# A change to a kernel

A Trainium2 kernel in raw Bass. Each change is traced through the code before it is run; then its result is given, and at the end why.

## The inputs

From the reference program:

~~~python
kernel_name = 'mk_decoder_postln_d1_seqx_r4_3ec612'
~~~

The reference program's inputs, by name, type and shape:

~~~text
x: float32 [8, 256, 256]
ctx_1024: float32 [8, 256, 256]
L0_attn_w_qkv: float32 [256, 768]
L0_attn_b_qkv: float32 [768]
L0_attn_w_proj: float32 [256, 256]
L0_attn_b_proj: float32 [256]
L0_xattn_Wq: float32 [256, 256]
L0_xattn_Wk: float32 [256, 256]
L0_xattn_Wv: float32 [256, 256]
L0_xattn_gru_wih: float32 [768, 256]
L0_xattn_gru_whh: float32 [768, 256]
L0_xattn_gru_bih: float32 [768]
L0_xattn_gru_bhh: float32 [768]
L0_xattn_slot_norm_w: float32 [256]
L0_xattn_input_norm_w: float32 [256]
L0_ffn_expert_sel: float32 [16, 256]
L0_ffn_keys: float32 [16, 256, 64]
L0_ffn_values: float32 [16, 64, 256]
L0_ffn_route_scale: float32 [1]
~~~

## The kernel

This version passes the check below. Parts that the changes do not touch are left out, as marked.

~~~python
from contextlib import ExitStack
import concourse.bass as bass
from concourse import mybir
F32, F32R, BF16 = mybir.dt.float32, mybir.dt.float32r, mybir.dt.bfloat16
ALU = mybir.AluOpType
ACT = mybir.ActivationFunctionType
AX = mybir.AxisListType
B, T, D = 8, 256, 256
P = 128
H, DH = 16, 16
NT = T // P
NC = D // P
G3 = 3 * D
NE, EH, TOPK = 16, 64, 4
NH = NE * EH // P
# ... lines 16 to 19 left out
HI, LO = 0, 1
PASSES = ((HI, HI), (HI, LO), (LO, HI))
HI_FIRST = ((HI, HI), (LO, HI), (HI, LO))
# ... lines 23 to 26 left out
CROSS_LINKS = UNITS * 3 + 2 * 2
EXPERT_LINKS = 2 * 11
def head(n):
    pair = 4 * (n // 2 % 2) + n // 4
# ... lines 31 to 38 stand in the diff
            return where.enter_context(nc.sbuf_tensor(name, shape, dt))
        def sem(name):
            return stack.enter_context(nc.semaphore(name))
        events = []
        passed = sem("passed")
        def event(name, per, step=1):
            events.append((sem(name), per * step))
            return events[-1][0]
        ident = sb("ident", [P, P])
# ... lines 48 to 52 left out
        wqkv_hl = sb("wqkv_hl", [P, 2, NC, G3], F32R)
        wproj_hl = sb("wproj_hl", [P, 2, NC, D], F32R)
        qk_w_hl = sb("qk_w_hl", [P, 2, NC, D], F32R)
        v_w_hl = sb("v_w_hl", [P, 2, NC, G3], F32R)
        whhT_hl = sb("whhT_hl", [P, 2, NC, G3], F32R)
# ... lines 58 to 87 stand in the diff
        xT_hl = sb("xT_hl", [P, 2, NC, T], F32R, where=s1)
        q_hl = sb("q_hl", [P, 2, NC, T], F32R, where=s1)
# ... lines 90 to 98 stand in the diff
        row_sum = sb("row_sum", [P, 2, NT, H], where=s1)
        inv_sum = sb("inv_sum", [P, NT, H], where=s1)
        inv_wide = sb("inv_wide", [P, NT, D], where=s1)
        inv_bc = sb("inv_bc", [P, NC, T], where=s1)
        yn = sb("yn", [P, NC, T], where=s1)
        y_hl = sb("y_hl", [P, 2, NC, T], F32R, where=s1)
        u1 = sb("u1", [P, NT, D], where=s1)
        stats1 = sb("stats1", [P, NT, 6], where=s1)
        mv1 = sb("mv1", [P, NT, 2], where=s1)
# ... lines 108 to 111 left out
        c_in = sb("c_in", [P, 2, NT, D], where=s2)
# ... lines 113 to 161 left out
        bank = [stack.enter_context(nc.psum_tensor(f"bank{n}", [P, 512], F32)) for n in range(8)]
        def halves(b):
            return bank[b][:, :].rearrange("p (a n) -> p a n", a=2)
        w_in = [sem(f"w_in{n}") for n in range(6)]
        consts = sem("consts")
        prep_mm = sem("prep_mm")
        prep_out = sem("prep_out")
        prep_act = sem("prep_act")
        prep_pool = sem("prep_pool")
        prep_dve = sem("prep_dve")
        done = [sem(f"phase_done{n}") for n in range(3)]
# ... lines 173 to 190 left out
        c_arr = [event(f"c_arr{j}", 1, 16) for j in range(2)]
# ... lines 192 to 225 left out
        for step in range(H + 2):
# ... lines 227 to 231 left out
        for name, n in ATTN_ORDER:
# ... lines 233 to 238 left out
            else:
                b, signal = {"xT": (0, xT_lo), "q": (1, q_lo), "k": (2, k_lo), "v": (0, v_ok),
# ... lines 241 to 267 left out
        for name, n in EXPERT_ORDER:
            b, signal, per = {"tT": (n, tT_lo, 2), "lg": (2, lg_ok, 2), "lT": (0, lx_ok, 2), "gT": (1 - n, gT_lo, 2),
                              "h": (4 + n % 2, h_relu, 8), "gb": (6 + n % 2, h_ok, 8), "o": (2 + n, u3_ok, 2)}[name]
            jobs3.append(((name, n), b, signal, per, n + 1 + (per if name == "tT" else 0)))
        def bank_free(jobs, i, key, final=False):
# ... lines 273 to 276 left out
            _, _, signal, per, k = before[-1] if before else last
# ... lines 278 to 283 left out
        def transpose4(pe, b, src):
            for c in range(2):
                for t in range(2):
                    mm = pe.transpose(halves(b)[:, c, t * P:(t + 1) * P], src(t, c), ident[:, :])
            return mm
        VG_ROWS = (((0, 2, 0),), ((0, 1, 0), (1, 1, 1)), ((0, 2, 1),))
        def f32(ap):
            return ap.bitcast(F32)
# ... lines 292 to 326 stand in the diff
                    sp.sem_inc(passed, 1)
                    sp.wait_ge(xr_ok, due(2, i, j + 1))
                    sp.sem_inc(passed, 1)
                    sp.dma_start(x_in[:, j, :, :], x[(i + 1) * 2 + j, :, :].rearrange("(t p) d -> p t d", p=P)).then_inc(x_arr[j], 16)
                def operands(n):
                    j = n % 2
                    sp.wait_ge(k_lo, due(2, i, n + 1))
                    sp.sem_inc(passed, 1)
                    sp.wait_ge(q_set, due(2, i, n + 1))
                    sp.sem_inc(passed, 1)
                    for strip in range(4):
                        sp.wait_ge(s_mm, due(32, i, 16 * (n - 1) + 4 * (strip + 1)))
                        sp.sem_inc(passed, 1)
                        rows_in = slice(32 * strip, 32 * strip + 32)
                        for quad, part in enumerate((HI, LO, HI)):
                            sp.dma_start(f32(k_op[32 * quad:32 * quad + 32, :, :]).rearrange("p (c s) t -> p c s t", s=4)[:, :, strip, :],
                                         f32(k_hl[rows_in, j, part, :, :])).then_inc(ops_in[strip], 16)
                        for quad, part in enumerate((HI, HI, LO)):
                            sp.dma_start(f32(q_op[32 * quad:32 * quad + 32, :, :, :]).rearrange("p (c s) e t -> p c s (e t)", s=4)[:, :, strip, :],
                                         f32(q_sep[rows_in, j, part, :, :, :]).rearrange("p c e t -> p c (e t)")
                                         ).then_inc(ops_in[strip], 16)
                if not last:
                    load(0)
                if not first:
# ... lines 351 to 358 stand in the diff
            sp.wait_ge(done[1], 4)
            with sp.Fori(0, PAIRS) as i:
                for j in range(2):
                    sp.wait_ge(cT_mm, due(2, i, j + 1, back=1))
# ... lines 363 to 369 stand in the diff
                    sp.wait_ge(y_ok, due(2, i, j + 1))
                    sp.sem_inc(passed, 1)
                    sp.dma_start(out[i * 2 + j, :, :].rearrange("(t p) d -> p t d", p=P), y_out[:, j, :, :]).then_inc(stored[j], 16)
# ... lines 373 to 375 left out
        def _(pool):
            pool.memset(ident[:, :], 0.0).then_inc(consts, 1)
            pool.memset(mask32[:, :], 0.0).then_inc(consts, 1)
            pool.wait_ge(consts, 2)
            pool.affine_select(out=ident[:, :], in_=ident[:, :], compare_op=ALU.not_equal, fill=1.0,
# ... lines 381 to 384 left out
            pool.tensor_copy(ident16[:, :], ident[:, :]).then_inc(consts, 1)
            for e in range(2):
                pool.tensor_copy(mask16[:, e, :], mask32[:, :]).then_inc(consts, 1)
# ... lines 388 to 401 stand in the diff
            def attention(i, first=False, last=False):
                def residual(j):
                    pool.wait_ge(x_arr[j], due(1, i, 2, step=16))
                    pool.wait_ge(u1_ok, due(2, i, j + 1))
                    for t in range(NT):
                        r = pool.tensor_tensor(xr[:, j, t, :], x_in[:, j, t, :], bp_row[:, :], ALU.add)
                    r.then_inc(xr_ok, 1)
                def values(n):
                    pool.wait_ge(v_ok, due(2, i, n + 1))
                    pool.wait_ge(pv_mm, due(32, i, 16 * n))
                    pool.sem_inc(passed, 1)
# ... lines 413 to 420 left out
                def heads_lo(j):
                    pool.wait_ge(y_hi, due(2, i, j + 1))
                    pool.tensor_tensor(y_hl[:, LO, :, :], yn[:, :, :], f32(y_hl[:, HI, :, :]), ALU.subtract).then_inc(y_lo, 1)
                if not first:
                    values(1)
# ... lines 426 to 429 left out
                if not first:
                    heads_lo(1)
                    rstd(i, var1, rstd1, std1, 2, 1)
                if not last:
# ... lines 434 to 439 stand in the diff
            pool.drain().then_inc(done[1], 1)
            pool.wait_ge(done[1], 4)
            def cross(i, first=False, last=False):
# ... lines 443 to 446 left out
                def next_slots_lo(j):
                    pool.wait_ge(sl_hi, due(6, i, 6 + j + 1))
                    pool.wait_ge(sl_ok, due(8, i, 8 + j + 1))
                    pool.tensor_tensor(slots_hl[:, j, LO, :, :], slots[:, j, :, :],
                                       f32(slots_hl[:, j, HI, :, :]), ALU.subtract).then_inc(sl_lo, 1)
# ... lines 452 to 455 left out
                def attn_lo(u):
                    j = u % 2
                    pool.wait_ge(at_hi, due(UNITS, i, u + 1))
                    pool.tensor_tensor(attn_hl[:, j, LO, :, :], attn[:, j, :, :],
                                                    f32(attn_hl[:, j, HI, :, :]), ALU.subtract).then_inc(at_lo, 1)
                if first:
                    context_scale()
                for u in range(0 if first else UNITS):
# ... lines 464 to 466 left out
                    if u < UNITS - 2:
                        j = u % 2
                        pool.wait_ge(sl_hi, due(6, i, 2 + u + 1))
                        pool.tensor_tensor(slots_hl[:, j, LO, :, :], slots[:, j, :, :],
                                                        f32(slots_hl[:, j, HI, :, :]), ALU.subtract).then_inc(sl_lo, 1)
# ... lines 472 to 486 left out
            pool.drain().then_inc(done[2], 1)
            pool.wait_ge(done[2], 4)
            pool.memset(spread32[:, :, :], 0.0).then_inc(consts, 1)
            pool.memset(f32(gateT_hl[:, :, :]), 0.0).then_inc(consts, 1)
            pool.memset(prb[:, :, NE:], -1.0).then_inc(consts, 1)
            pool.wait_ge(consts, 13)
            for n, off in enumerate((0, 32)):
                rows = spread32[off:off + 32, :, :].rearrange("p c (e m) -> p (c e) m", e=2)
                pool.affine_select(out=rows, in_=rows, compare_op=ALU.not_equal, fill=1.0, base=0,
                                   pattern=[[-1, NE], [0, EH]], channel_multiplier=1).then_inc(consts, 1)
            pool.wait_ge(consts, 15)
            pool.tensor_copy(spread[:, :, :], spread32[:, :, :]).then_inc(consts, 1)
            with pool.Fori(0, PAIRS) as i:
                for j in range(2):
                    for g in range(4):
                        n = 4 * j + g
                        pool.wait_ge(h_hi, due(8, i, n + 1))
                        pool.tensor_tensor(hid_hl[:, j, LO, 2 * g:2 * g + 2, :], hid[:, g, :, :],
                                                       f32(hid_hl[:, j, HI, 2 * g:2 * g + 2, :]), ALU.subtract).then_inc(h_lo, 1)
                for j in range(2):
                    rstd(i, var3, rstd3, std3, j + 1, j)
        @block.scalar
# ... lines 509 to 543 stand in the diff
                    act.wait_ge(v_mm, due(2, i, n))
                    copy(xT_hl[:, HI, :, :], halves(0)).then_inc(xT_hi, 1)
                def queries_hi(n):
                    act.wait_ge(q_mm, due(2, i, n + 1))
                    act.wait_ge(q_set, due(2, i, n))
                    for c in range(NC):
                        r = act.activation(q_hl[:, HI, c, :], halves(1)[:, c, :], ACT.Identity, bias=bq_col[:, c:c + 1])
# ... lines 551 to 558 left out
                def scale_heads(j):
                    act.wait_ge(ib_mm, due(2, i, j + 1))
                    copy(inv_bc[:, :, :], halves(1)).then_inc(ib_ok, 1)
                def heads_hi(j):
                    act.wait_ge(yn_ok, due(2, i, j + 1))
                    copy(y_hl[:, HI, :, :], yn[:, :, :]).then_inc(y_hi, 1)
                def text_out(j):
                    act.wait_ge(x1T_mm, due(2, i, j + 1))
                    copy(x1T[:, :, bass.ds(i * (2 * T) + j * T, T)], halves(1)).then_inc(x1T_ok, 1)
                def exps(step):
                    j, hp = step // 8, step % 8
                    for qt in range(NT):
                        lo, size = (0, P) if qt == 0 else (P, 2 * P)
# ... lines 572 to 578 left out
                def probs_out(step):
# ... lines 580 to 582 left out
                    copy(probT[:, n % 4, :], bank[7][:, 0:SQ]).then_inc(pT_odd, 1)
# ... lines 584 to 612 left out
                    keys_hi(2)
                if i is not FIRST:
                    steps(16, 17)
                    scale_heads(1)
# ... lines 617 to 622 stand in the diff
            act.drain().then_inc(done[1], 1)
            act.wait_ge(done[1], 4)
            def context_squares(r):
                for j in range(2):
                    act.wait_ge(c_arr[j], due(1, r, 2, step=16))
                    for t in range(NT):
                        ins = act.activation(junk[:, j, t, :], c_in[:, j, t, :], ACT.Square, accum_out=c_ss[:, j, t:t + 1])
                    ins.then_inc(c_sq, 1)
            def text_hi(r, j):
                act.wait_ge(cT_mm, due(2, r, 2 + j + 1))
                act.wait_ge(vg_mm, due(6, r, 6 + 3 * j))
                copy(cT_hl[:, HI, :, :], halves(BANK2["cT", j])).then_inc(cT_hi, 1)
# ... lines 635 to 647 left out
            def cross(i, first=False, last=False):
                def next_slots_hi(j):
                    act.wait_ge(hn_mm, due(UNITS, i, 5 + j))
                    copy(slots_hl[:, j, HI, :, :], x1T[:, :, bass.ds((i + 1) * (2 * T) + j * T, T)]).then_inc(sl_hi, 1)
# ... lines 652 to 656 left out
                def scale(u):
                    act.wait_ge(rb_mm, due(UNITS, i, u + 1))
                    copy(rs_bc[:, u % 2, :], bank[1][:, 0:T]).then_inc(rb_ok, 1)
# ... lines 660 to 666 left out
                def attn_hi(u):
                    j = u % 2
                    act.wait_ge(at_ok, due(UNITS, i, u + 1))
                    copy(attn_hl[:, j, HI, :, :], attn[:, j, :, :]).then_inc(at_hi, 1)
# ... lines 671 to 736 left out
            def experts(i, last):
# ... lines 738 to 756 left out
                def hidden_hi(n):
# ... lines 758 to 760 left out
                    copy(hid_hl[:, j, HI, 2 * g:2 * g + 2, :], hid[:, g, :, :]).then_inc(h_hi, 1)
# ... lines 762 to 792 left out
        def _(dve):
            def sub_hi(dst, src, hi):
                return dve.tensor_tensor(dst, src, f32(hi), ALU.subtract)
            prep = [0]
            def step(ins):
                ins.then_inc(prep_dve, 1)
                prep[0] += 1
                dve.wait_ge(prep_dve, prep[0])
            dve.wait_ge(prep_act, 1)
            step(dve.scalar_tensor_tensor(wqkv_hl[:, LO, :, 0:D], st_qkv[:, :, 0:D], float(DH) ** -0.5,
                                          f32(wqkv_hl[:, HI, :, 0:D]), ALU.mult, ALU.subtract))
# ... lines 804 to 838 stand in the diff
                ins.then_inc(chain, 1)
                dve.wait_ge(chain, i * per + next_link())
                dve.sem_inc(passed, 1)
                for t in range(NT):
# ... lines 843 to 845 left out
                dve.tensor_scalar(std[:, 0, :], mv[:, :, 1], LN_EPS, None, ALU.add).then_inc(var, 1)
# ... lines 847 to 854 left out
            def attention(i, last=False):
                links[0] = 0
                def text_lo(n):
                    dve.wait_ge(xT_hi, due(2, i, n + 1))
                    sub_hi(xT_hl[:, LO, :, :], halves(0), xT_hl[:, HI, :, :]).then_inc(xT_lo, 1)
# ... lines 860 to 904 left out
                def heads(j):
                    dve.wait_ge(ib_ok, due(2, i, j + 1))
                    dve.wait_ge(pv_mm, due(32, i, 16 * (j + 1)))
                    dve.tensor_tensor(yn[:, :, :], halves(3), inv_bc[:, :, :], ALU.mult).then_inc(yn_ok, 1)
                def residual(j):
                    dve.wait_ge(pr_mm, due(2, i, j + 1))
                    dve.wait_ge(xr_ok, due(2, i, j + 1))
                    dve.tensor_tensor(u1[:, :, :], halves(2), xr[:, j, :, :], ALU.add).then_inc(u1_ok, 1)
# ... lines 913 to 955 left out
                    values_out(2)
                if i is not FIRST:
                    residual(1)
# ... lines 959 to 964 stand in the diff
            dve.drain().then_inc(done[1], 1)
            dve.wait_ge(done[1], 4)
            def context_mean(r):
                for j in range(2):
                    dve.wait_ge(c_sq, due(2, r, 2 + j + 1))
                    dve.tensor_scalar(c_ms[:, j, :], c_ss[:, j, :], 1.0 / D, RMS_EPS, ALU.mult, ALU.add).then_inc(c_mean, 1)
            def text_lo(r, j):
                dve.wait_ge(cT_hi, due(2, r, 2 + j + 1))
                sub_hi(cT_hl[:, LO, :, :], halves(BANK2["cT", j]), cT_hl[:, HI, :, :]).then_inc(cT_lo, 1)
# ... lines 974 to 986 left out
            def cross(i, first=False, last=False):
# ... lines 988 to 991 left out
                def start(u):
                    dve.wait_ge(sq_ok, due(UNITS, i, u + 1))
                    dve.tensor_tensor(sq[:, 0, :], sq[:, 0, :], sq[:, 1, :], ALU.add).then_inc(sqs_ok, 1)
                def mean_square(u):
                    j = u % 2
                    dve.wait_ge(ss_mm, due(UNITS, i, u + 1))
                    dve.tensor_scalar(s_ms[:, j, :], bank[0][:, 0:NT], RMS_EPS, None, ALU.add).then_inc(ms_ok, 1)
# ... lines 999 to 1013 left out
                def totals(u):
                    dve.wait_ge(tt_mm, due(UNITS, i, u + 1))
                    dve.tensor_scalar(tot[:, :], bank[2][:, 0:T], RMS_EPS, None, ALU.add).then_inc(tt_ok, 1)
# ... lines 1017 to 1113 left out
            def experts(i, last):
# ... lines 1115 to 1118 left out
                def route(j):
# ... lines 1120 to 1131 left out
                    dve.sem_inc(passed, 1)
# ... lines 1133 to 1136 left out
                    dve.tensor_tensor(gate[:, :, :], prb[:, :, 0:NE], prbx[:, :, 0:NE], ALU.subtract).then_inc(expert_chain, 1)
                    dve.wait_ge(expert_chain, i * EXPERT_LINKS + next_link())
                    dve.tensor_reduce(gsum[:, :], gate[:, :, :], AX.X, ALU.add).then_inc(expert_chain, 1)
# ... lines 1140 to 1147 left out
                def gates_lo(j):
                    dve.wait_ge(gT_hi, due(2, i, j + 1))
                    sub_hi(gateT_hl[32:32 + NE, j, :], bank[1 - j][0:NE, 0:T], gateT_hl[0:NE, j, :]).then_inc(gT_lo, 1)
                def gated(n):
                    dve.wait_ge(h_relu, due(8, i, n + 1))
                    dve.wait_ge(gb_mm, due(8, i, n + 1))
                    dve.tensor_tensor(hid[:, n % 4, :, :], halves(6 + n % 2), hid[:, n % 4, :, :], ALU.mult).then_inc(h_ok, 1)
# ... lines 1155 to 1168 left out
                for j in range(2):
                    dve.wait_ge(o_mm, due(2, i, j + 1))
                    dve.wait_ge(y_ok, due(2, i, 1 if j else 2, back=1 - j))
                    dve.tensor_tensor(u3[:, :, :], halves(2 + j), x2[:, bass.ds(i * (2 * NT) + j * NT, NT), :], ALU.add).then_inc(u3_ok, 1)
# ... lines 1173 to 1177 left out
            text_lo(0, 0)
            text_lo(0, 1)
            with dve.Fori(0, PAIRS - 1) as i:
                experts(i, False)
# ... lines 1182 to 1214 stand in the diff
                    pe.wait_ge(read, count)
                    return b
                for name, n in ATTN_ORDER:
                    ahead = name in ("xT", "q", "k", "v") and n == 2
# ... lines 1219 to 1240 left out
                    elif name == "s":
# ... lines 1242 to 1245 left out
                        for qt in range(NT):
                            b = ready_bank(("s", 2 * n + qt))
                            rows = slice(qt * P, (qt + 1) * P)
# ... lines 1249 to 1260 left out
                    elif name == "pv":
# ... lines 1262 to 1265 left out
                        for e in range(2):
# ... lines 1267 to 1271 left out
                            pe.matmul(halves(3)[:, c, P:], v_pad[:, 1, head(at), :], probT[:, at % 4, T:],
                                      start=False, stop=at == H - 1, skip_group_check=True).then_inc(pv_mm, 1)
# ... lines 1274 to 1281 left out
                    elif name == "pr":
                        b = ready_bank((name, n))
                        pe.wait_ge(y_lo, due(2, i, n + 1))
                        for t in range(NT):
                            for c in range(NC):
                                mm = split3(pe, halves(b)[:, t, :], lambda a: y_hl[:, a, c, t * P:(t + 1) * P],
                                            lambda a: wproj_hl[:, a, c, :], c == 0, c == 1)
                        mm.then_inc(pr_mm, 1)
                    else:
                        b = ready_bank((name, n))
# ... lines 1292 to 1297 stand in the diff
            pe.drain().then_inc(done[1], 1)
            pe.wait_ge(done[1], 4)
            def context_text(r, j):
                b, read, count = bank_free(jobs2, r, ("cT", j))
                pe.wait_ge(read, count)
                pe.wait_ge(c_arr[j], due(1, r, 2, step=16))
                transpose4(pe, b, lambda t, c: c_in[:, j, t, c * P:(c + 1) * P]).then_inc(cT_mm, 1)
            def context_keys(r, j):
                pe.wait_ge(cT_lo, due(2, r, 2 + j + 1))
                b, read, count = bank_free(jobs2, r, ("kT", j))
                pe.wait_ge(read, count)
# ... lines 1309 to 1313 left out
            def context_values(r, j):
                for g in range(3):
                    b, read, count = bank_free(jobs2, r, ("vg", 3 * j + g))
                    pe.wait_ge(read, count)
# ... lines 1318 to 1323 left out
            def cross(i, first=False, last=False):
                def start(u):
                    j = u % 2
                    b, read, count = bank_free(jobs2, i, ("ss", u))
                    pe.wait_ge(read, count)
# ... lines 1329 to 1332 left out
                    b, read, count = bank_free(jobs2, i, ("sc", u))
                    pe.wait_ge(read, count)
# ... lines 1335 to 1344 left out
                    b, read, count = bank_free(jobs2, i, ("rb", u))
                    pe.wait_ge(read, count)
# ... lines 1347 to 1351 left out
                def state(u):
                    j = u % 2
                    for n, name in enumerate(("r", "z", "hn")):
                        b, read, count = bank_free(jobs2, i, (name, u))
                        pe.wait_ge(read, count)
                        for m in range(NC):
                            cols = slice(n * D + m * P, n * D + (m + 1) * P)
# ... lines 1359 to 1362 left out
                def totals(u):
                    j = u % 2
                    b, read, count = bank_free(jobs2, i, ("tt", u))
# ... lines 1366 to 1371 left out
                def inputs(u):
# ... lines 1373 to 1375 left out
                    for n, b, ev in ((0, 4, r_mm), (2, 7, xn_mm), (1, 5, z_mm)):
                        if n == 2:
                            b, read, count = bank_free(jobs2, i, ("xn", u))
# ... lines 1379 to 1388 left out
                def text(j):
                    b, read, count = bank_free(jobs2, i, ("uT", j), last)
# ... lines 1391 to 1432 left out
            def experts(i, last):
                for name, n in EXPERT_ORDER:
                    if name == "tT" and last:
                        continue
                    b, read, count = bank_free(jobs3, i, (name, n))
                    pe.wait_ge(read, count)
# ... lines 1439 to 1448 left out
                    elif name == "lT":
                        pe.wait_ge(lg_ok, due(2, i, j + 1))
                        pe.sem_inc(passed, 1)
# ... lines 1452 to 1471 left out
                    else:
                        pe.wait_ge(h_lo, due(8, i, 4 * j + 4))
                        for t in range(NT):
                            for m in range(NH):
                                mm = split3(pe, halves(b)[:, t, :], lambda a: hid_hl[:, j, a, m, t * P:(t + 1) * P],
                                            lambda a: values_hl[:, a, m, :], m == 0, m == NH - 1)
# ... lines 1478 to 1480 left out
                text(j)
            pe.wait_ge(consts, 16)
            with pe.Fori(0, PAIRS - 1) as i:
# ... lines 1484 to 1505 stand in the diff
~~~

## The check

Each version is built for the chip and then run in the instruction-level simulator with its race detector on. The run must end, and the outputs must be finite and agree with the reference within bounds. A version can fail by a data race, a semaphore race, a deadlock, NaN or inf, wrong values, a read of memory that it has not written, or a refusal by the build. The simulator fills memory that was never written with NaN and refuses most reads of bytes that still belong to an earlier tile.

## Change 1, to the kernel above

~~~diff
--- before.py
+++ after.py
@@ -31,8 +31,7 @@
     return 2 * pair + n % 2
 def due(per, i, k, back=0, step=1):
     return (i * per + (1 - back) * per + k) * step
-def decoder_layer(nc, x, ctx_in, w_qkv, b_qkv, w_proj, b_proj, wq, wk, wv, wih, whh, bih, bhh,
-                  slot_w, input_w, expert_sel, keys, values, route_scale, out):
+def decoder_layer(nc, x, ctx, w_qkv, w_proj, wq, wk, wv, wihT, whhT, eselT, keys, values, cols, lines, out):
     stack = ExitStack()
     with stack:
         def sb(name, shape, dt=F32, where=stack):
@@ -58,30 +57,18 @@
         eselT_hl = sb("eselT_hl", [P, 2, NC, NE], F32R)
         keys_hl = sb("keys_hl", [P, 2, NC, NE * EH], F32R)
         values_hl = sb("values_hl", [P, 2, NH, D], F32R)
-        bq_col = sb("bq_col", [P, 2 * NC])
-        bv_row = sb("bv_row", [P, D])
-        bp_row = sb("bp_row", [P, D])
-        bih_col = sb("bih_col", [P, 6])
-        bhh_col = sb("bhh_col", [P, 6])
+        cols_sb = sb("cols_sb", [P, 21])
+        lines_sb = sb("lines_sb", [P, 2, D])
+        bq_col, bih_col, bhh_col = cols_sb[:, 0:4], cols_sb[:, 4:10], cols_sb[:, 10:16]
+        slot_col, input_col, route_col = cols_sb[:, 16:18], cols_sb[:, 18:20], cols_sb[:, 20:21]
+        bv_row, bp_row = lines_sb[:, 0, :], lines_sb[:, 1, :]
         brz_col = sb("brz_col", [P, 4])
-        slot_col = sb("slot_col", [P, NC])
-        input_col = sb("input_col", [P, NC])
-        route_col = sb("route_col", [P, 1])
         member = sb("member", [P, 2])
+        sk = ExitStack()
+        st_keys = sb("st_keys", [P, NC, NE * EH], where=sk)
+        st_values = sb("st_values", [P, NH, D], where=sk)
+        sk.close()
         x1T = sb("x1T", [P, NC, B * T])
-        s0 = ExitStack()
-        st_qkv = sb("st_qkv", [P, NC, G3], where=s0)
-        st_proj = sb("st_proj", [P, NC, D], where=s0)
-        st_wq = sb("st_wq", [P, NC, D], where=s0)
-        st_wk = sb("st_wk", [P, NC, D], where=s0)
-        st_wv = sb("st_wv", [P, NC, D], where=s0)
-        st_ih = sb("st_ih", [P, 6, D], where=s0)
-        st_hh = sb("st_hh", [P, 6, D], where=s0)
-        st_ihT = sb("st_ihT", [P, NC, G3], where=s0)
-        st_keys = sb("st_keys", [P, NC, NE * EH], where=s0)
-        st_values = sb("st_values", [P, NH, D], where=s0)
-        st_esel = sb("st_esel", [NE, D], where=s0)
-        s0.close()
         s1 = ExitStack()
         x_in = sb("x_in", [P, 2, NT, D], where=s1)
         xr = sb("xr", [P, 2, NT, D], where=s1)
@@ -90,9 +77,21 @@
         q_sep = sb("q_sep", [P, 2, 2, NC, 2, T], F32R, where=s1)
         k_hl = sb("k_hl", [P, 2, 2, NC, T], F32R, where=s1)
         v_sb = sb("v_sb", [P, 2, NT, D], where=s1)
+        v_pad = sb("v_pad", [P, NT, H, P], where=s1)
         k_op = sb("k_op", [3 * 32, H // 2, T], F32R, where=s1)
+        sq_ = ExitStack()
+        st_qkv = sb("st_qkv", [P, NC, G3], where=sq_)
+        sq_.close()
         q_op = sb("q_op", [3 * 32, H // 2, 2, T], F32R, where=s1)
-        v_pad = sb("v_pad", [P, NT, H, P], where=s1)
+        s0 = ExitStack()
+        st_proj = sb("st_proj", [P, NC, D], where=s0)
+        st_wq = sb("st_wq", [P, NC, D], where=s0)
+        st_wk = sb("st_wk", [P, NC, D], where=s0)
+        st_wv = sb("st_wv", [P, NC, D], where=s0)
+        st_ihT = sb("st_ihT", [P, NC, G3], where=s0)
+        st_hhT = sb("st_hhT", [P, NC, G3], where=s0)
+        st_esel = sb("st_esel", [P, NC, NE], where=s0)
+        s0.close()
         prob = sb("prob", [P, 2, 2, SQ], where=s1)
         probT = sb("probT", [P, 4, SQ], where=s1)
         neg_max = sb("neg_max", [P, H // 2, NT, 2], where=s1)
@@ -292,35 +291,10 @@
         block = stack.enter_context(nc.Block())
         @block.sync
         def _(sp):
-            for signal, count in events:
-                sp.sem_inc(signal, count)
             def rows(w, n):
                 return w.rearrange("(c p) n -> p c n", p=P)
-            with nc.allow_non_contiguous_dma("biases by column"):
-                sp.dma_start(st_qkv[:, :, :], rows(w_qkv, NC)).then_inc(w_in[0], 16)
-                sp.dma_start(st_hh[:, :, :], rows(whh, 6)).then_inc(w_in[1], 16)
-                sp.dma_start(st_ih[:, :, :], rows(wih, 6)).then_inc(w_in[4], 16)
-                sp.dma_start(bq_col[:, :], b_qkv[0:2 * D].rearrange("(c p) -> p c", p=P)).then_inc(w_in[0], 16)
-                sp.dma_start(bv_row[:, :], b_qkv[2 * D:3 * D].partition_broadcast(P)).then_inc(w_in[0], 16)
-                sp.dma_start(bp_row[:, :], b_proj.partition_broadcast(P)).then_inc(w_in[0], 16)
-                sp.dma_start(st_esel[:, :], expert_sel).then_inc(w_in[5], 16)
-                sp.dma_start(st_wk[:, :, :], rows(wk, NC)).then_inc(w_in[5], 16)
-                sp.dma_start(st_wq[:, :, :], rows(wq, NC)).then_inc(w_in[5], 16)
-                sp.dma_start(st_wv[:, :, :], rows(wv, NC)).then_inc(w_in[5], 16)
-                sp.dma_start(bih_col[:, :], bih.rearrange("(c p) -> p c", p=P)).then_inc(w_in[2], 16)
-                sp.dma_start(bhh_col[:, :], bhh.rearrange("(c p) -> p c", p=P)).then_inc(w_in[2], 16)
-                sp.dma_start(slot_col[:, :], slot_w.rearrange("(c p) -> p c", p=P)).then_inc(w_in[2], 16)
-                sp.dma_start(input_col[:, :], input_w.rearrange("(c p) -> p c", p=P)).then_inc(w_in[2], 16)
-                sp.dma_start(route_col[:, :], route_scale.partition_broadcast(P)).then_inc(w_in[2], 16)
-                sp.dma_start(st_proj[:, :, :], rows(w_proj, NC)).then_inc(w_in[3], 16)
-                for c in range(NC):
-                    sp.dma_start(st_keys[:, c, :].rearrange("p (e h) -> p e h", e=NE),
-                                 keys[:, c * P:(c + 1) * P, :].rearrange("e p h -> p e h")).then_inc(w_in[3], 16)
-                sp.dma_start(st_values[:, :, :],
-                             values.rearrange("e h v -> (e h) v").rearrange("(c p) v -> p c v", p=P)
-                             ).then_inc(w_in[3], 16)
-            sp.wait_ge(prep_act, 2)
-            sp.wait_ge(prep_dve, 2)
+            sp.dma_start(st_qkv[:, :, :], rows(w_qkv, NC)).then_inc(w_in[0], 16)
+            sp.dma_start(cols_sb[:, :], cols).then_inc(w_in[0], 16)
             def attention(i, first=False, last=False):
                 def load(j):
                     sp.wait_ge(xT_mm, due(2, i, j + 1))
@@ -351,8 +325,13 @@
                     operands(1)
                 if not last:
                     load(1)
+                if first:
+                    sp.dma_start(st_keys[:, :, :], rows(keys, NC)).then_inc(w_in[3], 16)
+                if not last:
                     operands(2)
             attention(-1, first=True)
+            sp.dma_start(st_values[:, :, :], rows(values, NH)).then_inc(w_in[3], 16)
+            sp.wait_ge(done[0], 4)
             with sp.Fori(0, PAIRS - 1) as i:
                 attention(i)
             attention(PAIRS - 1, last=True)
@@ -363,7 +342,7 @@
                     sp.sem_inc(passed, 1)
                     sp.wait_ge(c_sq, due(2, i, j + 1, back=1))
                     sp.sem_inc(passed, 1)
-                    sp.dma_start(c_in[:, j, :, :], ctx_in[i * 2 + j, :, :].rearrange("(t p) d -> p t d", p=P)).then_inc(c_arr[j], 16)
+                    sp.dma_start(c_in[:, j, :, :], ctx[i * 2 + j, :, :].rearrange("(t p) d -> p t d", p=P)).then_inc(c_arr[j], 16)
             sp.wait_ge(done[2], 4)
             with sp.Fori(0, PAIRS) as i:
                 for j in range(2):
@@ -388,14 +367,9 @@
             pool.memset(mean_col[:, :], 1.0 / D).then_inc(consts, 1)
             pool.memset(half_neg[:, :], -0.5).then_inc(consts, 1)
             pool.wait_ge(consts, 9)
-            for n, (part, staged) in enumerate(((wproj_hl, st_proj), (keys_hl, st_keys))):
-                pool.wait_ge(prep_act, 16 + n)
-                pool.tensor_tensor(part[:, LO, :, :], staged[:, :, :], f32(part[:, HI, :, :]), ALU.subtract).then_inc(prep_pool, 1)
-            pool.wait_ge(prep_pool, 2)
-            pool.drain().then_inc(done[0], 1)
-            pool.wait_ge(done[0], 4)
             pool.memset(v_pad[:, :, :, :], 0.0).then_inc(consts, 1)
             pool.wait_ge(consts, 10)
+            pool.wait_ge(w_in[1], 16)
             def rstd(i, var, ev, std, k, slot):
                 pool.wait_ge(var, due(2, i, k))
                 pool.tensor_tensor(std[:, 1, :], std[:, 0, :], half_neg[:, :], ALU.pow).then_inc(ev, 1)
@@ -434,6 +408,12 @@
                     values(2)
                     residual(1)
             attention(-1, first=True)
+            for n, (part, staged) in enumerate(((wproj_hl, st_proj), (keys_hl, st_keys))):
+                pool.wait_ge(prep_act, (6, 8)[n])
+                pool.tensor_tensor(part[:, LO, :, :], staged[:, :, :], f32(part[:, HI, :, :]), ALU.subtract).then_inc(prep_pool, 1)
+            pool.wait_ge(prep_pool, 2)
+            pool.drain().then_inc(done[0], 1)
+            pool.wait_ge(done[0], 4)
             with pool.Fori(0, PAIRS - 1) as i:
                 attention(i)
             attention(PAIRS - 1, last=True)
@@ -509,35 +489,37 @@
         def _(act):
             def copy(dst, src, **kw):
                 return act.activation(dst, src, ACT.Copy, **kw)
-            act.wait_ge(w_in[0], 64)
+            def rows(w, n):
+                return w.rearrange("(c p) n -> p c n", p=P)
+            act.dma_start(lines_sb[:, :, :], lines.rearrange("p (a n) -> p a n", a=2)).then_inc(w_in[1], 16)
+            act.dma_start(st_wk[:, :, :], rows(wk, NC)).then_inc(w_in[5], 16)
+            act.dma_start(st_wq[:, :, :], rows(wq, NC)).then_inc(w_in[5], 16)
+            act.dma_start(st_wv[:, :, :], rows(wv, NC)).then_inc(w_in[4], 16)
+            act.dma_start(st_ihT[:, :, :], rows(wihT, NC)).then_inc(w_in[4], 16)
+            act.dma_start(st_hhT[:, :, :], rows(whhT, NC)).then_inc(w_in[2], 16)
+            act.dma_start(st_proj[:, :, :], rows(w_proj, NC)).then_inc(w_in[2], 16)
+            act.dma_start(st_esel[:, :, :], rows(eselT, NC)).then_inc(w_in[2], 16)
+            act.wait_ge(w_in[0], 32)
             copy(wqkv_hl[:, HI, :, 0:D], st_qkv[:, :, 0:D], scale=float(DH) ** -0.5).then_inc(prep_act, 1)
             copy(wqkv_hl[:, HI, :, D:], st_qkv[:, :, D:]).then_inc(prep_act, 1)
-            for c in range(NC):
-                for half, blocks in enumerate((slice(0, 4 * P), slice(4 * P, G3))):
-                    act.wait_ge(prep_mm, 2 * c + half + 1)
-                    copy(whhT_hl[:, HI, c, blocks], bank[2 * c + half][:, 0:blocks.stop - blocks.start]).then_inc(prep_act, 1)
-            for c in range(NC):
-                for half, blocks in enumerate((slice(0, 4 * P), slice(4 * P, G3))):
-                    act.wait_ge(prep_mm, 4 + 2 * c + half + 1)
-                    copy(st_ihT[:, c, blocks], bank[4 + 2 * c + half][:, 0:blocks.stop - blocks.start]).then_inc(prep_act, 1)
-            act.wait_ge(prep_mm, 9)
-            copy(eselT_hl[:, HI, :, :], bank[0][:, 0:NC * NE].rearrange("p (c e) -> p c e", c=NC)).then_inc(prep_act, 1)
-            act.wait_ge(w_in[2], 80)
-            for c in range(NC):
-                act.wait_ge(prep_mm, 10 + c)
-                act.activation(qk_w_hl[:, HI, c, :], bank[1 + c][:, 0:D], ACT.Identity, scale=input_col[:, c:c + 1]).then_inc(prep_act, 1)
-            for c in range(NC):
-                if c == 1:
-                    act.wait_ge(w_in[3], 64)
-                    copy(wproj_hl[:, HI, :, :], st_proj[:, :, :]).then_inc(prep_act, 1)
-                    copy(keys_hl[:, HI, :, :], st_keys[:, :, :]).then_inc(prep_act, 1)
-                    copy(values_hl[:, HI, :, :], st_values[:, :, :]).then_inc(prep_act, 1)
-                for half, blocks in enumerate((slice(0, 4 * P), slice(4 * P, G3))):
-                    act.wait_ge(prep_mm, 12 + 2 * c + half)
-                    act.activation(v_w_hl[:, HI, c, blocks], bank[3 + 2 * c + half][:, 0:blocks.stop - blocks.start],
-                                   ACT.Identity, scale=input_col[:, c:c + 1]).then_inc(prep_act, 1)
-            act.drain().then_inc(done[0], 1)
-            act.wait_ge(done[0], 4)
+            def prepare():
+                for c in range(NC):
+                    act.wait_ge(prep_mm, 1)
+                    act.activation(qk_w_hl[:, HI, c, :], halves(7)[:, c, :], ACT.Identity, scale=input_col[:, c:c + 1]).then_inc(prep_act, 1)
+                act.wait_ge(w_in[2], 48)
+                copy(whhT_hl[:, HI, :, :], st_hhT[:, :, :]).then_inc(prep_act, 1)
+                copy(wproj_hl[:, HI, :, :], st_proj[:, :, :]).then_inc(prep_act, 1)
+                copy(eselT_hl[:, HI, :, :], st_esel[:, :, :]).then_inc(prep_act, 1)
+                act.wait_ge(w_in[3], 32)
+                copy(keys_hl[:, HI, :, :], st_keys[:, :, :]).then_inc(prep_act, 1)
+                for c in range(NC):
+                    for half, blocks in enumerate((slice(0, 4 * P), slice(4 * P, G3))):
+                        act.wait_ge(prep_mm, 2 + 2 * c + half)
+                        act.activation(v_w_hl[:, HI, c, blocks], bank[3 + 2 * c + half][:, 0:blocks.stop - blocks.start],
+                                       ACT.Identity, scale=input_col[:, c:c + 1]).then_inc(prep_act, 1)
+                copy(values_hl[:, HI, :, :], st_values[:, :, :]).then_inc(prep_act, 1)
+                act.drain().then_inc(done[0], 1)
+                act.wait_ge(done[0], 4)
             def attention(i, last=False):
                 def text_hi(n):
                     act.wait_ge(xT_mm, due(2, i, n + 1))
@@ -617,6 +599,7 @@
                     heads_hi(1)
                     text_out(1)
             attention(FIRST)
+            prepare()
             with act.Fori(0, PAIRS - 1) as i:
                 attention(i)
             attention(PAIRS - 1, last=True)
@@ -804,35 +787,31 @@
             dve.wait_ge(prep_act, 2)
             step(sub_hi(wqkv_hl[:, LO, :, D:], st_qkv[:, :, D:], wqkv_hl[:, HI, :, D:]))
             step(dve.tensor_scalar(bq_col[:, 0:NC], bq_col[:, 0:NC], float(DH) ** -0.5, None, ALU.mult))
-            for c in range(NC):
-                for half, blocks in enumerate((slice(0, 4 * P), slice(4 * P, G3))):
-                    dve.wait_ge(prep_act, 3 + 2 * c + half)
-                    step(sub_hi(whhT_hl[:, LO, c, blocks], bank[2 * c + half][:, 0:blocks.stop - blocks.start], whhT_hl[:, HI, c, blocks]))
-            dve.drain().then_inc(prep_out, 1)
-            dve.wait_ge(w_in[2], 80)
-            step(dve.tensor_tensor(brz_col[:, :], bih_col[:, 0:4], bhh_col[:, 0:4], ALU.add))
-            step(dve.tensor_scalar(brz_col[:, :], brz_col[:, :], 0.5, None, ALU.mult))
-            step(dve.tensor_scalar(slot_col[:, :], slot_col[:, :], float(D) ** -0.5, None, ALU.mult))
             dve.wait_ge(consts, 9)
             for e in range(2):
                 step(dve.tensor_reduce(member[:, e:e + 1], ident[:, :].rearrange("p (h e d) -> p e h d", e=2, d=DH)[:, e, :, :],
                                        AX.XY, ALU.add))
-            dve.wait_ge(prep_act, 11)
-            step(sub_hi(eselT_hl[:, LO, :, :], bank[0][:, 0:NC * NE].rearrange("p (c e) -> p c e", c=NC), eselT_hl[:, HI, :, :]))
-            for c in range(NC):
-                dve.wait_ge(prep_act, 12 + c)
-                step(dve.scalar_tensor_tensor(qk_w_hl[:, LO, c, :], bank[1 + c][:, 0:D], input_col[:, c:c + 1],
-                                              f32(qk_w_hl[:, HI, c, :]), ALU.mult, ALU.subtract))
-            for c in range(NC):
-                if c == 1:
-                    dve.wait_ge(prep_act, 18)
-                    step(sub_hi(values_hl[:, LO, :, :], st_values[:, :, :], values_hl[:, HI, :, :]))
-                for half, blocks in enumerate((slice(0, 4 * P), slice(4 * P, G3))):
-                    dve.wait_ge(prep_act, (14, 19)[c] + half)
-                    step(dve.scalar_tensor_tensor(v_w_hl[:, LO, c, blocks], bank[3 + 2 * c + half][:, 0:blocks.stop - blocks.start],
-                                                  input_col[:, c:c + 1], f32(v_w_hl[:, HI, c, blocks]), ALU.mult, ALU.subtract))
-            dve.drain().then_inc(done[0], 1)
-            dve.wait_ge(done[0], 4)
+            step(dve.tensor_tensor(brz_col[:, :], bih_col[:, 0:4], bhh_col[:, 0:4], ALU.add))
+            step(dve.tensor_scalar(brz_col[:, :], brz_col[:, :], 0.5, None, ALU.mult))
+            step(dve.tensor_scalar(slot_col[:, :], slot_col[:, :], float(D) ** -0.5, None, ALU.mult))
+            def prepare():
+                for c in range(NC):
+                    dve.wait_ge(prep_act, 3 + c)
+                    step(dve.scalar_tensor_tensor(qk_w_hl[:, LO, c, :], halves(7)[:, c, :], input_col[:, c:c + 1],
+                                                  f32(qk_w_hl[:, HI, c, :]), ALU.mult, ALU.subtract))
+                dve.wait_ge(prep_act, 5)
+                step(sub_hi(whhT_hl[:, LO, :, :], st_hhT[:, :, :], whhT_hl[:, HI, :, :]))
+                dve.wait_ge(prep_act, 7)
+                step(sub_hi(eselT_hl[:, LO, :, :], st_esel[:, :, :], eselT_hl[:, HI, :, :]))
+                for c in range(NC):
+                    for half, blocks in enumerate((slice(0, 4 * P), slice(4 * P, G3))):
+                        dve.wait_ge(prep_act, 9 + 2 * c + half)
+                        step(dve.scalar_tensor_tensor(v_w_hl[:, LO, c, blocks], bank[3 + 2 * c + half][:, 0:blocks.stop - blocks.start],
+                                                      input_col[:, c:c + 1], f32(v_w_hl[:, HI, c, blocks]), ALU.mult, ALU.subtract))
+                dve.wait_ge(prep_act, 13)
+                step(sub_hi(values_hl[:, LO, :, :], st_values[:, :, :], values_hl[:, HI, :, :]))
+                dve.drain().then_inc(done[0], 1)
+                dve.wait_ge(done[0], 4)
             def moments(i, chain, per, src, stats, mv, std, var):
                 for t in range(NT):
                     ins = dve.bn_stats(stats[:, t, :], src(t))
@@ -959,6 +938,7 @@
                     norm(1)
                     assert links[0] == ATTN_LINKS
             attention(FIRST)
+            prepare()
             with dve.Fori(0, PAIRS - 1) as i:
                 attention(i)
             attention(PAIRS - 1, last=True)
@@ -1182,33 +1162,24 @@
             experts(PAIRS - 1, True)
         @block.tensor
         def _(pe):
+            for signal, count in events:
+                pe.sem_inc(signal, count)
             pe.wait_ge(consts, 9)
-            for n, (w, arrived) in enumerate(((st_hh, w_in[1]), (st_ih, w_in[4]))):
-                pe.wait_ge(arrived, 16)
+            def prepare():
+                pe.wait_ge(w_in[5], 32)
                 for c in range(NC):
-                    for half in range(2):
-                        for q in range(4 if half == 0 else 2):
-                            mm = pe.transpose(bank[4 * n + 2 * c + half][:, q * P:(q + 1) * P],
-                                              w[:, 4 * half + q, c * P:(c + 1) * P], ident[:, :])
+                    for o in range(NC):
+                        mm = pe.matmul(halves(7)[:, c, :], st_wk[:, o, c * P:(c + 1) * P], st_wq[:, o, :], start=o == 0, stop=o == 1)
+                mm.then_inc(prep_mm, 1)
+                pe.wait_ge(w_in[4], 32)
+                for c in range(NC):
+                    for b, lo, size in ((3 + 2 * c, 0, 512), (4 + 2 * c, 512, 256)):
+                        for o in range(NC):
+                            mm = pe.matmul(bank[b][:, 0:size], st_wv[:, o, c * P:(c + 1) * P], st_ihT[:, o, lo:lo + size],
+                                           start=o == 0, stop=o == 1)
                         mm.then_inc(prep_mm, 1)
-            pe.wait_ge(prep_out, 1)
-            pe.wait_ge(prep_act, 10)
-            pe.wait_ge(w_in[5], 64)
-            for c in range(NC):
-                mm = pe.transpose(bank[0][:, c * NE:(c + 1) * NE], st_esel[:, c * P:(c + 1) * P], ident[0:NE, 0:NE])
-            mm.then_inc(prep_mm, 1)
-            for c in range(NC):
-                for o in range(NC):
-                    mm = pe.matmul(bank[1 + c][:, 0:D], st_wk[:, o, c * P:(c + 1) * P], st_wq[:, o, :], start=o == 0, stop=o == 1)
-                mm.then_inc(prep_mm, 1)
-            for c in range(NC):
-                for b, lo, size in ((3 + 2 * c, 0, 512), (4 + 2 * c, 512, 256)):
-                    for o in range(NC):
-                        mm = pe.matmul(bank[b][:, 0:size], st_wv[:, o, c * P:(c + 1) * P], st_ihT[:, o, lo:lo + size],
-                                       start=o == 0, stop=o == 1)
-                    mm.then_inc(prep_mm, 1)
-            pe.drain().then_inc(done[0], 1)
-            pe.wait_ge(done[0], 4)
+                pe.drain().then_inc(done[0], 1)
+                pe.wait_ge(done[0], 4)
             def attention(i, last=False):
                 def ready_bank(key):
                     b, read, count = bank_free(jobs1, i, key, last)
@@ -1292,6 +1263,7 @@
                         pe.wait_ge(x1_ok, due(2, i, n + 1))
                         transpose4(pe, b, lambda t, c: u1[:, t, c * P:(c + 1) * P]).then_inc(x1T_mm, 1)
             attention(FIRST)
+            prepare()
             with pe.Fori(0, PAIRS - 1) as i:
                 attention(i)
             attention(PAIRS - 1, last=True)
@@ -1484,22 +1456,35 @@
                 experts(i, False)
             experts(PAIRS - 1, True)
         s3.close()
-_INS = ['x', 'ctx_1024', 'L0_attn_w_qkv', 'L0_attn_b_qkv', 'L0_attn_w_proj', 'L0_attn_b_proj', 'L0_xattn_Wq',
-        'L0_xattn_Wk', 'L0_xattn_Wv', 'L0_xattn_gru_wih', 'L0_xattn_gru_whh', 'L0_xattn_gru_bih', 'L0_xattn_gru_bhh',
-        'L0_xattn_slot_norm_w', 'L0_xattn_input_norm_w', 'L0_ffn_expert_sel', 'L0_ffn_keys', 'L0_ffn_values',
-        'L0_ffn_route_scale']
+def laid_out(inputs):
+    import numpy as _np
+    def of(name):
+        return _np.asarray(inputs[name])
+    def by_column(name):
+        return of(name).reshape(-1, P).T
+    cols = [by_column('L0_attn_b_qkv')[:, 0:2 * NC], by_column('L0_xattn_gru_bih'), by_column('L0_xattn_gru_bhh'),
+            by_column('L0_xattn_slot_norm_w'), by_column('L0_xattn_input_norm_w'),
+            _np.broadcast_to(of('L0_ffn_route_scale'), (P, 1))]
+    lines = [_np.broadcast_to(of('L0_attn_b_qkv')[2 * D:], (P, D)), _np.broadcast_to(of('L0_attn_b_proj'), (P, D))]
+    return {
+        'x': of('x'), 'ctx': of('ctx_1024'), 'w_qkv': of('L0_attn_w_qkv'), 'w_proj': of('L0_attn_w_proj'),
+        'wq': of('L0_xattn_Wq'), 'wk': of('L0_xattn_Wk'), 'wv': of('L0_xattn_Wv'),
+        'wihT': of('L0_xattn_gru_wih').T, 'whhT': of('L0_xattn_gru_whh').T, 'eselT': of('L0_ffn_expert_sel').T,
+        'keys': of('L0_ffn_keys').transpose(1, 0, 2).reshape(D, NE * EH), 'values': of('L0_ffn_values').reshape(NE * EH, D),
+        'cols': _np.concatenate(cols, axis=1), 'lines': _np.concatenate(lines, axis=1),
+    }
 def kernel(**inputs):
     import numpy as _np
     import concourse.bacc as _bacc
     from concourse import mybir as _mybir
     from concourse.bass_utils import run_bass_kernel_spmd as _run
     nc = _bacc.Bacc("TRN2", target_bir_lowering=False, num_devices=1)
-    arrays, args = {}, []
-    for name in _INS:
-        a = _np.ascontiguousarray(inputs[name])
+    arrays, args = {}, {}
+    for name, a in laid_out(inputs).items():
+        a = _np.ascontiguousarray(a)
         arrays[f"in_{name}_dram"] = a
-        args.append(nc.dram_tensor(f"in_{name}_dram", a.shape, _mybir.dt.from_np(a.dtype), kind="ExternalInput").ap())
-    args.append(nc.dram_tensor("out_dram", (B, T, D), _mybir.dt.float32, kind="ExternalOutput").ap())
-    decoder_layer(nc, *args)
+        args[name] = nc.dram_tensor(f"in_{name}_dram", a.shape, _mybir.dt.from_np(a.dtype), kind="ExternalInput").ap()
+    args["out"] = nc.dram_tensor("out_dram", (B, T, D), _mybir.dt.float32, kind="ExternalOutput").ap()
+    decoder_layer(nc, **args)
     r = _run(nc, [arrays], core_ids=[0])
     return r.results[0]["out_dram"]
~~~

### Trace

1. The diff, hunk by hunk.
- Signature: host-laid operands `cols`, `lines`, `wihT`, `whhT`, `eselT`, reshaped `keys` and `values`.
- SBUF: `cols_sb`, `lines_sb` with views; `st_keys`/`st_values` under `x1T`; `st_qkv` under `q_op`; the other staging tiles under `prob` onward.
- SP: the initial event increments, most weight DMAs and the `prep_act`/`prep_dve` waits go; `st_keys` is loaded late, then `st_values`, then a `done[0]` wait.
- Pool: subtractions and `done[0]` move behind `attention(-1)`; `w_in[1]` wait added.
- ACT: eight DMAs; `prepare()` after `attention(FIRST)`; qk weights read from bank 7.
- DVE: the same move, new `prep_act` counts.
- PE: event increments; `prepare()` into bank 7 and banks 3 to 6; the transposes go.
- Host: `laid_out` and keyword arguments.

2. Are operand shapes consistent? `cols` has 4+6+6+2+2+1 = 21 columns, and the views cut 0:4, 4:10, 10:16, 16:18, 18:20, 20:21 in that order. `lines` is [128, 512], split by `a=2`. `keys` becomes [256, 1024], `values` [1024, 256], and the transposed GRU weights [256, 768]; each fits `rows`. DMAs issued from ACT are legal HWDGE copies.

3. Semaphore counts.
- `w_in[0]`: two DMAs, wait 32. `w_in[5]`: wk and wq, 32. `w_in[4]`: wv and wihT, 32. `w_in[2]`: three, 48. `w_in[3]`: two, 32. `w_in[1]`: one, 16. All are full totals.
- `prep_act`: wqkv 1, 2; qk 3, 4; whh 5; wproj 6; esel 7; keys 8; v_w 9 to 12; values 13. Pool waits 6 and 8. DVE waits 3+c, 5, 7, 9+2c+half, 13. They match.
- `prep_mm`: qk 1, then 2 to 5; ACT waits 1 and 2+2c+half.
- `done[0]`: Pool, ACT, DVE and PE give 4.

4. Could the moved barrier deadlock? SP issues `st_keys` after `load(1)` and before `operands(2)`, and `st_values` after that. ACT's keys copy waits for both. `operands(2)` needs `k_lo` and `q_set` at due(2,-1,3) = 3, from work of `attention(FIRST)`, which precedes every `prepare()`. Its `s_mm` waits run from 20 to 32, which the start value covers. No cycle appears.

5. Do the start increments on PE race? PE runs them before any work. SP's `load(0)` waits `xT_mm` and `xr_ok` at 1, met only by the start value of 2: Pool's first `xr_ok` increment needs `x_arr` at 32, hence the DMA issued behind that same wait. The value 32 itself needs both the start 16 and the DMA's 16. In the printed first-trip paths ACT and DVE depend on PE results issued after the increments, such as `xT_mm` at 3.

6. `st_qkv` under `q_op`: 6 KiB under 16 KiB. Readers are two ACT copies and two DVE steps. DVE waits on `prep_act` 1 and 2, and each `step` waits for its own completion, before DVE enters attention. SP writes `q_op` only after `k_lo` reaches 3. The key projection behind it needs the text operand, and `xT_lo` is issued by DVE after those steps. The same chain orders `wqkv_hl` and the scaled `bq_col` before their use by PE and ACT, replacing the lost barrier; the exact PE wait lines for "q" and "k" are left out.

7. `st_keys`, `st_values` under `x1T`: 8+8 KiB against 16 KiB. `x1T` is written by `text_out`, which runs only when `i is not FIRST`, hence after ACT's `act.wait_ge(done[0], 4)`; Pool and DVE arrive there only after their reads. Closed.

8. Staging under `prob` onward: 2+2+2+2+6+6 KiB plus 128 bytes, about 20 KiB. `prob`, `inv_*`, `yn`, `y_hl`, `u1` serve heads and DVE's residuals, which the first trip skips. The `done[0]` barrier separates them. `v_pad`, `xr`, `k_hl` and `q_sep` lie ahead of the staging and do not overlap.

9. `lines_sb`: who reads it? Pool's `residual` reads `bp_row`, after `pool.wait_ge(w_in[1], 16)`. The reader of `bv_row` is left out: it may be Pool's `values` (covered) or DVE's `values_out`. No printed DVE line waits on `w_in[1]`. On Pool it is safe; on DVE it would race. The printed lines do not settle it.

10. Bank 7. Two groups, c = 0 then c = 1, use the two halves of one bank; the second `start` clears written bits but not data, and the first group is already finished. One increment follows both, and ACT waits for it. ACT then reads half 0, raises `prep_act` to 3, and reads half 1, while DVE, released at 3, may read half 0. Earlier these were banks 1 and 2. The Trainium skill's PSUM page says two engines on one bank and quadrant collide on hardware, reads against reads included. The two accesses are both reads, on disjoint bytes, and no write by PE overlaps them; as a data race by bytes there is nothing to report. Whether the detector reports bank meetings of two reads cannot be read from the code.

11. Banks 3 to 6: ACT reads bank 3, then 4, while DVE follows one bank behind; `prep_act` 9 to 12 orders ACT before DVE per bank. Attention's first trip uses banks 0 to 2, so PE's early `prepare()` writes touch nothing in use. The next writers of banks 3 to 7 stand behind `done[0]`.

12. Column tiles: DVE scales `slot_col` and `bq_col` in place after ACT has seen `w_in[0]` at 32 and raised `prep_act`. ACT reads `input_col`, different columns. `consts` still reaches 9, then 10, unchanged for later waits of 13 to 16.

13. Weighing: counts, aliasing and barrier agree throughout. Two doubts remain, the paired reads in bank 7 and the unseen reader of `bv_row`; either would appear as B. The riskiest new access that closes is SP's `q_op` write over `st_qkv`, closed by `sp.wait_ge(k_lo, due(2, i, n + 1))`. A narrow pass is forecast.

Verdict before the run: it passes the check (chance of passing: 56 in 100).

### Result

The version failed with a data race.

~~~text
PsumBankConflict: PSUM bank conflict (core 0): DVE READ(bank7) and the earlier Activation READ(bank7) both use PSUM bank 7, partitions 0-31, and nothing orders them: the earlier instruction is Activation instruction #17 and engine DVE is only synchronized with Activation instructions through #16.
Prior Instruction I-675 : ACT Activation wait:S[prep_mm]>=1 out=[dt.float32r@qk_w_hl_set+256:[[1024, 128], [1, 256]]] in=[dt.float32@bank7_set+256:[[512, 128], [1, 256]], 0, dt.float32@cols_sb_set+19:[[21, 128], [1, 1]], 0] func=ActivationFunctionType.Identity  update:S[prep_act]++1
Current Instruction I-1869 : DVE TensorScalarPtr wait:S[prep_act]>=3 out=[dt.float32r@qk_w_hl_set+512:[[1024, 128], [1, 256]]] in=[dt.float32@bank7_set:[[512, 128], [1, 256]], dt.float32@cols_sb_set+18:[[21, 128], [1, 1]], dt.float32@qk_w_hl_set:[[1024, 128], [1, 256]]] op0=AluOpType.mult reverse0=False op1=AluOpType.subtract reverse1=False apply_transpose=False is_tensor_scalar_addr=False is_scalar_tensor_tensor=True is_tensor_tensor_scan=False negate_second_output=False  update:S[prep_dve]++1
~~~

## Trying a fix

Step 10 found this fault: DVE I-1869, released at `prep_act` 3, reads `bank7`, while ACT I-675, instruction #17, reads it at +256; DVE knows Activation only through #16. DVE must wait for 4, ACT's second read, before its first. Banks 3 to 6 need no change.

~~~diff
--- before.py
+++ after.py
@@ -797,5 +797,5 @@
             def prepare():
                 for c in range(NC):
-                    dve.wait_ge(prep_act, 3 + c)
+                    dve.wait_ge(prep_act, 4)
                     step(dve.scalar_tensor_tensor(qk_w_hl[:, LO, c, :], halves(7)[:, c, :], input_col[:, c:c + 1],
                                                   f32(qk_w_hl[:, HI, c, :]), ALU.mult, ALU.subtract))
~~~

At 4 both ACT reads of bank 7 are complete, and ACT's next bank is 3, so DVE has bank 7 alone. No count moves and ACT does not wait for DVE there, so no cycle arises. The reported instruction stands behind `attention(FIRST)` in DVE's order, so an uncovered `bv_row` read on DVE would likely have shown first. What remains is a fault behind the `done[0]` barrier or in left-out lines. Chance of passing: 88 in 100.

The patched version passed the check.

The pass confirms that `dve.wait_ge(prep_act, 4)` closes the reported conflict and that no second fault stood behind it in this check; the patched version was not run on a chip. It cures the fault. It gives up the overlap of DVE's first qk step with ACT's second read, which the bank rule forbids. The forecast's word on `bv_row` rests on left-out lines and is marked likely.

## Why change 1 failed

The rule that decides the case goes by bank and partitions, not by bytes: ACT and DVE may not read one PSUM bank in the same 32-partition quadrant unless something orders them. The check counts a breach as a data race, and the Trainium skill's PSUM page states the rule per bank and quadrant. Before the change, `bank[1 + c]` gave each c its own bank, so the staggered wait `12 + c` was enough.

On a chip the two reads could collide too. That page reports overlapping ScalarE and VectorE reads of one bank and quadrant raising `PSUM_COLLISION`, with colliding readers mostly getting wrong data.

The trace in hindsight. Step 10 went wrong. It found the exact pair and cited the rule "reads against reads included", then set it aside: "as a data race by bytes there is nothing to report". It left open whether the detector goes by bank, and the message shows that it does. Step 10 should have ended as a finding, and step 13 as a forecast of a data race.

Step 11 holds: banks 3 to 6 are separate, so DVE following one bank behind ACT is safe there. The removed `bank[1 + c]` lines beside the new `halves(7)` showed that the old stagger had lost its protection.

Step 9's doubt about the reader of `bv_row` is not decided by the printed lines. The patched version leaves those lines as they were and passed, so the check met no race there.

To carry over. When a change packs results that had separate PSUM banks into halves of one bank, recheck every staggered wait between two engines that access them: even two reads of disjoint columns conflict when they share a bank and quadrant and nothing orders them.
